# A change to a kernel

A Trainium2 kernel in raw Bass. Each change is traced through the code before it is run; then its result is given, and at the end why.

## The inputs

From the reference program:

~~~python
kernel_name = 'mk_macaron_d1_jaxref_r4_a535d3'
~~~

The reference program's inputs, by name, type and shape:

~~~text
L0_attn_x: float32 [1, 4096, 256]
L0_attn_WQ: float32 [16, 16, 256]
L0_attn_WK: float32 [16, 16, 256]
L0_attn_WV: float32 [16, 16, 256]
L0_attn_WO: float32 [16, 256, 16]
L0_ffn_W_exp: float32 [256, 1024]
L0_ffn_b_exp: float32 [1024]
L0_ffn_up_weights: float32 [10, 512, 2, 2]
L0_ffn_up_bias: float32 [1024]
L0_ffn_down_weights: float32 [10, 512, 2, 2]
L0_ffn_W_con: float32 [1024, 256]
L0_ffn_b_con: float32 [256]
L0_ffn_down_bias: float32 [256]
~~~

## The kernel

This version passes the check below. Parts that the changes do not touch are left out, as marked.

~~~python
import concourse.bass as bass
from concourse import mybir
from contextlib import ExitStack
f32 = mybir.dt.float32
f32r = mybir.dt.float32r
i32 = mybir.dt.int32
bf16 = mybir.dt.bfloat16
ALU = mybir.AluOpType
ACT = mybir.ActivationFunctionType
AX = mybir.AxisListType
S, D, H, DH = 4096, 256, 16, 16
HID, STAGES = 1024, 10
P = 128
TILE = 512
NT = S // TILE
NB = S // P
BT = TILE // P
DK = D // P
HB = HID // P
INNER = 7
DV = DH + 1
# ... lines 22 to 27 left out
EPS = 1e-5
RSQRT_BITS = 0x5F3759DF
ORDER = [5, 4, 3, 2, 1, 0, 6, 7]
RANK = {j: ORDER.index(j) for j in ORDER}
CH = [(j, c) for j in ORDER for c in range(j, -1, -1)]
NCH = len(CH)
LAST = {j: max(n for n, (a, _) in enumerate(CH) if a == j) for j in range(NT)}
NMX = NCH * BT
AHEAD = 23
UNITS = [(j, c, k) for j, c in CH for k in range(BT)]
NU = len(UNITS)
# ... lines 39 to 47 stand in the diff
       for j in range(NT)]
MX0_START = [sum(len(m) for m in MX0[:j]) for j in range(NT)]
H_AHEAD = 7
# ... lines 51 to 56 stand in the diff
MAX_BANKS = (4, 5, 7, 3)
O_BANK = 6
def w_offset(s):
    return 2 * HB * (2 ** s - 1)
def place(j):
    return (j + 2) % NT
W_LEN = w_offset(INNER)
MU_ORDER = (0, 2, 1, 3)
def program(nc, x, w_exp_t, up_w, outer, down_w, w_con, b_con, down_b, wq, wk, wv, wo, out):
    ctx = ExitStack()
    with ctx:
        def sb(name, shape, dt=f32):
            return ctx.enter_context(nc.sbuf_tensor(name, shape, dt))
        def sem(name):
            return ctx.enter_context(nc.semaphore(name))
        X = sb("X", [P, NB, D])
        OA = sb("OA", [P, NB, D])
        V = sb("V", [P, NB, H, DV])
        KT = sb("KT", [P, S])
        QT = sb("QT", [P, S])
        PG = sb("PG", [P, HB, TILE])
        PB = [PG[:, i, :] for i in range(P_BUFFERS)]
        VH = sb("VH", [P, NB, DV])
        MU, MUL = sb("MU", [P, DK, HID]), sb("MUL", [P, DK, HID])
        MD = sb("MD", [P, HB, D])
        WQ, WK, WO = (sb(n, [P, DK, D]) for n in ("WQ", "WK", "WO"))
        XN = sb("XN", [P, BT, D])
        XTH, XTL = (sb(n, [P, DK, TILE]) for n in ("XTH", "XTL"))
        X2 = sb("X2", [P, PARTS, DK, TILE])
        X2H, X2L = X2[:, 0, :, :], X2[:, 1, :, :]
        W2 = sb("W2", [P, PARTS, 3, DK, D])
# ... lines 88 to 92 left out
        OS3 = sb("OS3", [P, O_BUFFERS, P])
        OS = [OS3[:, i, :] for i in range(O_BUFFERS)]
        MASK = sb("MASK", [P, TILE + 3 * P], bf16)
# ... lines 96 to 108 left out
        MXP = sb("MXP", [P, NB, NT])
        NEGM = sb("NEGM", [P, NB // 2])
        MP = sb("MP", [P, 2, PARTS, NB // 2])
        MT = [sb(f"MT{i}", [P, Q32]) for i in range(2)]
        PS = ctx.enter_context(nc.psum_tensor("PS", [P, 8 * 512], f32))
        def bank(b, n=512):
            return PS[:, b * 512:b * 512 + n]
        def tr_bank(seq):
            return 4 if seq == seq_f2(0) else 0
        def y_bank(b, y=None):
            return bank((4 if y == Y_W0 else 6) + b % 2, D)
# ... lines 120 to 123 left out
        def turn_bank(kind, i):
            return 2 + TURNS.index((kind, i)) % 2
        def before_in_bank(kind, i):
            n = TURNS.index((kind, i))
            return TURNS[n - 2] if n >= 2 else None
        GH, GL = (t[:, :].rearrange("p (b t) -> p b t", b=HB) for t in (KT, QT))
        MDH = W2[:, :, :, :, :].rearrange("p a w k d -> p (a w k d)")[:, 0:HB * D].rearrange("p (b d) -> p b d", b=HB)
        MDL = X2[:, :, :, :].rearrange("p a k t -> p (a k t)").rearrange("p (b d) -> p b d", b=HB)
        CK, CQ, NK, NQ = KT[0:NEXT, :], QT[0:NEXT, :], KT[NEXT:P, :], QT[NEXT:P, :]
        oa = OA[:, :, :].rearrange("p a b -> p (a b)")
        vv = V[:, :, :, :].rearrange("p a b c -> p (a b c)")
# ... lines 135 to 140 stand in the diff
            return dict(w=w, a=[t[:, a:a + HID], t[:, a + HID:a + 2 * HID]])
        FOLD_A = 2 * HB * (D + 1)
        FU, FD = fold_scratch(oa), fold_scratch(vv)
        V_TAIL = NB * H * DV - DK * D
        WV = vv[:, V_TAIL:V_TAIL + DK * D].rearrange("p (k d) -> p k d", k=DK)
        BW = D + 1
        WE = g_[:, 0:HB * BW].rearrange("p (b d) -> p b d", b=HB)
        WC = MD
        T0 = oa[:, 0:HB * BW].rearrange("p (b d) -> p b d", b=HB)
        T1 = oa[:, HB * BW:2 * HB * BW].rearrange("p (b d) -> p b d", b=HB)
        TT = oa[:, FOLD_A + HID:FOLD_A + HID + HB * BW].rearrange("p (b d) -> p b d", b=HB)
        AT = oa[:, FOLD_A:FOLD_A + HID]
        def wc_block(b):
            return WC[:, b, :]
        o_parts = nc.dram_tensor("o_parts", [H, Q32, S], f32).ap()
        scratch = {n: nc.dram_tensor(f"{n}_parts", [PARTS, H * DH, S], f32).ap() for n in "qk"}
        const_rdy, dve_seq, pool_seq = sem("const_rdy"), sem("dve_seq"), sem("pool_seq")
        in_up, in_down = ([sem(f"{n}{s}") for s in range(INNER)] for n in ("in_up", "in_down"))
        in_we, in_wc, in_d, in_proj, in_bias = (
            sem(n) for n in ("in_we", "in_wc", "in_d", "in_proj", "in_bias"))
        x_in = [sem(f"x_in{t}") for t in range(NT)]
        a_up, a_down = sem("a_up"), sem("a_down")
        fold_ps, mix_a, mix_v, mu_ps, mu_ev, mu_low, xt_high = (
            sem(n) for n in ("fold_ps", "mix_a", "mix_v", "mu_ps", "mu_ev", "mu_low", "xt_high"))
        at_ps, at_ev, md_ps, md_ev, gb_rdy, ob_rdy = (
            sem(n) for n in ("at_ps", "at_ev", "md_ps", "md_ev", "gb_rdy", "ob_rdy"))
        bns_done, ln_step, var_rdy, std_rdy = sem("bns_done"), sem("ln_step"), sem("var_rdy"), sem("std_rdy")
        xn_rdy, tr_ps, xt_rdy, xb_rdy = sem("xn_rdy"), sem("tr_ps"), sem("xt_rdy"), sem("xb_rdy")
        ot_rdy, x2_half = sem("ot_rdy"), sem("x2_half")
        w_high, w_low, x2_high, x2_rdy = sem("w_high"), sem("w_low"), sem("x2_high"), sem("x2_rdy")
        os_out = [sem(f"os_out{i}") for i in range(O_BUFFERS)]
        ld_o = [sem(f"ld_o{i}") for i in range(2)]
        h_ps, gelu_done, y_ps, y_ev = sem("h_ps"), sem("gelu_done"), sem("y_ps"), sem("y_ev")
        qk_ps, hi_done, parts_done = (
            sem(n) for n in ("qk_ps", "hi_done", "parts_done"))
        parts_out = [sem(f"parts_out{i}") for i in range(4)]
        v_ps, v_ev = sem("v_ps"), sem("v_ev")
        att_init = sem("att_init")
        ld_ck, ld_cq, ld_nk, ld_nq = ([sem(f"ld_{n}{t}") for t in range(NT)] for n in ("ck", "cq", "nk", "nq"))
# ... lines 180 to 185 stand in the diff
        mdh_rdy, mdl_rdy, gl_rdy = sem("mdh_rdy"), sem("mdl_rdy"), sem("gl_rdy")
        passed = [sem(f"passed_{e}") for e in ("pool", "dve", "pe", "sp")]
        FREE_Y, FREE_H, FREE_QK, FREE_V, FREE_MX = 2, 4, 4, 2, 2
        def seq_f(t):
            return 2 * t - 1 if t else 0
        def seq_p(t):
            return 2 * t + 2 if t < NT - 1 else 2 * NT - 1
        def seq_f2(k):
            return 2 * NT + k
        def tile_at(k):
            return ORDER[k]
# ... lines 197 to 209 left out
        def pair(late, place):
            k = ("h5", "qk", "h7", "v").index(place)
# ... lines 212 to 234 left out
        def mix_steps(down):
            order = (9, 8, 7) if down else (7, 8, 9)
            wt = DD if down else DU
            for k, s in enumerate(order):
                t = 2 ** (s - INNER)
                for b in range(HB):
                    bit = (b // t) & 1
                    pb = (b // (2 * t)) * t + b % t
                    ia, ib = (bit, 2 + bit) if down else (2 * bit, 2 * bit + 1)
                    yield k, b, b & ~t, b | t, wt[:, s - INNER, pb, ia:ia + 1], wt[:, s - INNER, pb, ib:ib + 1]
        def mix_src(down, k, b):
            if k == 0:
                return wc_block(b) if down else bank(b, BW)
            w = D if down else BW
            return (T0, T1)[k % 2][:, b, 0:w]
# ... lines 250 to 256 stand in the diff
            h, i = divmod(u, NU)
            return h, i // BT, *UNITS[i]
        def group_units(g):
            return range(GROUP * g, min(GROUP * (g + 1), UNIT_N))
# ... lines 261 to 277 stand in the diff
                LAST[ORDER[FIRST_ROWS - 1]] + 1) * BT
            return [h * NU + m - MX_AHEAD for m in range(first, last) if h * NU + m >= MX_AHEAD]
        def split_group(i):
            return split_items(i)[-1] // GROUP + 1
        def splits_in(g):
            return [(i, k) for i in range(1, 2 * H) for k in range(4) if split_group(i) + k // GROUP == g]
        LAST_BANKS = [(MX_UNITS + i) % S_BANKS for i in range(S_BANKS)] + [MAX_BANKS[3], MAX_BANKS[2]]
        def s_bank(u):
            return u % S_BANKS if u < MX_UNITS else LAST_BANKS[(u - MX_UNITS) % len(LAST_BANKS)]
        def mx_bank(u):
            return MAX_BANKS[u % len(MAX_BANKS)]
# ... lines 289 to 299 left out
        def _(sp):
            for w in range(4):
                sp.sem_inc(parts_out[w], 16)
            for s in range(0, INNER, 2):
                inner_weights(sp, up_w, FU["w"], s, in_up[s])
            for t in range(NT):
                sp.dma_start(X[:, t * BT:(t + 1) * BT, :], x_v[t]).then_inc(x_in[t], 16)
# ... lines 307 to 316 left out
            def load_k(kt, h, c, sig):
                ts, hs = slice(c * TILE, (c + 1) * TILE), slice(h * DH, (h + 1) * DH)
                sp.dma_start(kt[0:2 * DH, ts], scratch["k"][0:2, hs, ts]).then_inc(sig, 16)
                sp.dma_start(kt[2 * DH:3 * DH, ts], scratch["k"][0:1, hs, ts]).then_inc(sig, 16)
            def load_q(qt, h, j, sig):
                ts, hs = slice(j * TILE, (j + 1) * TILE), slice(h * DH, (h + 1) * DH)
                to = slice(place(j) * TILE, (place(j) + 1) * TILE)
                sp.dma_start(qt[0:2 * DH, to], scratch["q"][0:1, hs, ts].to_broadcast([2, DH, TILE])).then_inc(sig, 16)
                sp.dma_start(qt[2 * DH:3 * DH, to], scratch["q"][1:2, hs, ts]).then_inc(sig, 16)
            def load_m(i):
# ... lines 327 to 330 left out
                for to, sig in ((CQ, m_ld[g]), (NQ, m_ld_n[g])) if i >= 2 * (H - 1) else ((CQ, m_ld[g]),):
                    rows = to[SC:SM, c0:c0 + S // 2].rearrange("a (b q t) -> a b q t", b=half, q=BT)
                    for q in range(BT):
                        sp.dma_start(rows[:, :, q, :], MT[g][q * Q32:(q + 1) * Q32, :]).then_inc(sig, 16)
            def store_sums(h, j):
                q = h * NT + RANK[j]
                sp.wait_ge(os_ev, q + 1)
                sp.dma_start(o_parts[h, :, j * TILE:(j + 1) * TILE].rearrange("v (b t) -> b v t", b=BT),
                             OS[q % O_BUFFERS][:, :]).then_inc(os_out[q % O_BUFFERS], 16)
            def load_sums(k):
                j = tile_at(k)
                q = (H - 1) * NT + k
                sp.wait_ge(os_out[q % O_BUFFERS], 16 * (q // O_BUFFERS + 1))
                if k >= 2:
                    sp.wait_ge(ot_rdy, k - 1)
                ts = slice(j * TILE, (j + 1) * TILE)
                for i in range(DK):
                    hs = slice(i * P // DH, (i + 1) * P // DH)
                    sp.dma_start(OT[k % 2][:, i, :], o_parts[hs, 0:DH, ts]).then_inc(ld_o[k % 2], 16)
                    sp.dma_start(SUMS[k % 2][:, i, :], o_parts[hs, DH:DV, ts].to_broadcast([P // DH, DH, TILE])
                                 ).then_inc(ld_o[k % 2], 16)
            def store_part(t, w):
                part = PART_AT[w]
                sp.wait_ge(parts_done, t * 4 + w + 1 + FREE_QK)
                dst = scratch["q" if part < 2 else "k"][:, (part % 2) * P:(part % 2 + 1) * P, t * TILE:(t + 1) * TILE]
                sp.dma_start(dst.rearrange("a p t -> p a t"), SP3[w][:, :, :]
                             ).then_inc(parts_out[w], 16)
            for t in range(NT):
# ... lines 359 to 362 left out
                if t == 0:
                    sp.wait_ge(att_init, 1)
                sp.wait_ge(parts_out[0], 16 * (t + 2))
# ... lines 366 to 368 left out
                sp.wait_ge(parts_out[1], 16 * (t + 2))
                load_k(NK, 0, t, ld_nk[t])
                load_k(CK, 0, t, ld_ck[t])
            for w in (2, 3):
                sp.wait_ge(parts_out[w], 16 * (NT + 1))
            def split_slot(i):
                return (split_group(i) + 2) * GROUP // BT - 2
            for s in range(-AHEAD, H * NCH + 3):
# ... lines 377 to 381 left out
                if j == NT - 1 or c == 0:
                    sp.wait_ge(mx_ps, max(h * NMX + BT * (n + 1), AHEAD * BT))
# ... lines 384 to 399 left out
                for h, j in tile_ended(s - 3):
                    if h == H - 1 and RANK[j] < 2:
                        load_sums(RANK[j])
            out_v = out.rearrange("(t b p) d -> t p b d", p=P, b=BT)
            for k in range(NT):
# ... lines 405 to 408 left out
                sp.dma_start(out_v[t], X[:, tile_blocks(t), :]).then_inc(out_done, 16)
# ... lines 410 to 414 left out
        def _(pool):
# ... lines 416 to 424 left out
            nc.gpsimd.affine_select(out=MASK[:, :], in_=MASK[:, :], compare_op=ALU.is_ge, fill=-1e30, base=3 * P,
                                    pattern=[[-1, TILE + 3 * P]], channel_multiplier=1).then_inc(const_rdy, 1)
# ... lines 427 to 430 left out
            nc.gpsimd.memset(CK[NEXT // 2:NEXT, :], 1.0).then_inc(att_init, 1)
            pool.wait_ge(att_init, 1)
            inner_product(nc.gpsimd, FD, link, in_down)
            pool.sem_inc(a_down, 1)
            def add_bias(t, n):
                pool.wait_ge(xn_rdy, n + 1)
                nc.gpsimd.tensor_tensor(X[:, tile_blocks(t), :], X[:, tile_blocks(t), :],
                                        OB[:, :].unsqueeze(1).to_broadcast([P, BT, D]), ALU.add).then_inc(xb_rdy, 1)
# ... lines 439 to 441 left out
            def copy_v(h, c):
                if h:
                    pool.wait_ge(pv_done, (h - 1) * NU + (CH.index((NT - 1, c)) + 1) * BT)
                    pool.sem_inc(passed[0], 1)
                nc.gpsimd.tensor_copy(VH[:, c * BT:(c + 1) * BT, :],
                                      V[:, c * BT:(c + 1) * BT, h, :]).then_inc(vh_rdy[c], 1)
            def mask(u):
                _, _, j, c, kb = unit(u)
                if j == c:
                    pool.wait_ge(exp_done, u + 1)
                    pool.sem_inc(passed[0], 1)
# ... lines 453 to 458 stand in the diff
                    if j == NT - 1 and k == BT - 1 and h < H - 1:
                        copy_v(h + 1, c)
            pool.wait_ge(v_ev, NT * BT + FREE_V)
            for c in ORDER:
                copy_v(0, c)
# ... lines 464 to 469 stand in the diff
                    pool.wait_ge(gelu_done, (k + NT) * HB + b + 1 + FREE_H)
                    nc.gpsimd.tensor_tensor(GL[:, b, :].bitcast(f32r), G[:, b, :], GH[:, b, :], ALU.subtract
                                            ).then_inc(gl_rdy, 1)
            for k in range(NT):
                add_bias(tile_at(k), k + 2 * NT)
                low_hidden(k)
        @block.scalar
        def _(act):
            act.sem_inc(gelu_done, FREE_H)
            act.sem_inc(v_ev, FREE_V)
            for s in range(1, INNER, 2):
# ... lines 481 to 487 left out
            def mix_a_side(down, stages, blocks=range(HB)):
                for k, b, ia, ib, wa, wb in mix_steps(down):
# ... lines 490 to 495 left out
                    nc.scalar.activation(TT[:, b, 0:D if down else BW], mix_src(down, k, ia), ACT.Copy,
# ... lines 497 to 500 left out
            for n, i in enumerate(MU_ORDER):
                act.wait_ge(mu_ps, n + 1)
                nc.scalar.activation(MU[:, i // 2, (i % 2) * 512:(i % 2 + 1) * 512].bitcast(f32r), bank(2 + n), ACT.Copy
                                     ).then_inc(mu_ev, 1)
            def gelus(n, y, blocks=range(HB)):
                act.wait_ge(y_ps, y * BT + 1)
                for b in blocks:
                    act.wait_ge(h_ps, n * HB + b + 1)
                    src = bank(turn_bank("h", n * HB + b) if isinstance(n, int) and n < NT else 2 + b % 4)
# ... lines 510 to 515 left out
            def take_md():
                for i in range(2):
                    act.wait_ge(at_ps, i + 1)
                    nc.scalar.activation(AT[:, i * 512:(i + 1) * 512], bank(6 + i), ACT.Copy).then_inc(at_ev, 1)
                for i in range(4):
                    act.wait_ge(md_ps, i + 1)
                    nc.scalar.activation(MD[:, 2 * i:2 * i + 2, :].rearrange("p a b -> p (a b)"), bank(5 + i % 3), ACT.Copy,
                                         scale=0.5).then_inc(md_ev, 1)
            def high_weights():
                act.wait_ge(in_proj, 64)
                for i, w in enumerate((WQ, WK, WV)):
                    nc.scalar.activation(WH[:, i, :, :].bitcast(f32r), w[:, :, :], ACT.Copy
                                         ).then_inc(w_high, 1)
            def high_parts(t):
                for w in range(4):
                    act.wait_ge(parts_out[w], t * 16 + 16)
                    act.wait_ge(qk_ps, t * 4 + w + 1)
                    nc.scalar.activation(SP3[w][:, 0, :].bitcast(f32r), bank(turn_bank("qk", t * 4 + w)), ACT.Copy).then_inc(hi_done, 1)
            def take_v(t, blocks=range(BT)):
                for b in blocks:
                    act.wait_ge(v_ps, t * BT + b + 1)
                    nc.scalar.activation(V[:, t * BT + b, :, 0:DH],
                                         y_bank(b).rearrange("p (h v) -> p h v", v=DH), ACT.Copy
                                         ).then_inc(v_ev, 1)
            for t in range(NT + 1):
                if t == NT:
# ... lines 542 to 547 left out
                    nc.scalar.activation(X2H[:, 1, :].bitcast(f32r), bank(1), ACT.Copy).then_inc(x2_half, 1)
# ... lines 549 to 556 left out
                elif t < NT:
# ... lines 558 to 563 left out
                    take_md()
                    high_weights()
                    std(1, slice(0, NB - 2 * BT))
                    nc.scalar.activation(SQRT_FIRST[:, :], ident[:, 0:1], ACT.Gelu)
                if t and t != NT - 1:
                    take_v(t - 1)
            def exponential(u):
                _, _, j, c, k = unit(u)
                q0 = P * k if j == c else 0
                if u >= P_BUFFERS:
                    act.wait_ge(pv_done, u - P_BUFFERS + 1)
# ... lines 575 to 591 stand in the diff
                if k:
                    act.wait_ge(gl_rdy, k * HB)
                gelus(k + NT, y_f2(k) - 1)
                std(k + NT + 3, slice(0, BT))
            act.wait_ge(gl_rdy, (NT - 1) * HB)
            gelus(2 * NT - 1, Y_LAST)
        @block.vector
        def _(dve):
            seq = [0]
            def link(ins):
                seq[0] += 1
# ... lines 603 to 606 left out
            dve.sem_inc(mx_red, FREE_MX)
            nc.vector.memset(MXP[:, :, :], -3e38)
            inner_product(nc.vector, FU, link, in_up)
            dve.sem_inc(a_up, 1)
            def stats(t, b):
                nc.vector.bn_stats(BNS[:, block_at(t, b), :].rearrange("p o s -> p (o s)"),
                                   X[:, block_at(t, b), :].rearrange("p o d -> p (o d)")).then_inc(bns_done, 1)
# ... lines 614 to 619 left out
            def finish_stats(k, cols, w, done, before_std=None, here=False):
# ... lines 621 to 623 left out
                L = [LN[:, i, 0:w] for i in range(4)]
                me, mo = BNS[:, cols, 1], BNS[:, cols, 4]
                ve, vo = BNS[:, cols, 2], BNS[:, cols, 5]
                dve.wait_ge(bns_done, done)
                nc.vector.tensor_tensor(L[0], me, mo, ALU.add)
                step(nc.vector.tensor_tensor(L[1], me, mo, ALU.subtract), 1)
                nc.vector.tensor_scalar(MEAN[:, cols], L[0], 0.5, None, ALU.mult)
                step(nc.vector.tensor_tensor(L[2], L[1], L[1], ALU.mult), 2)
                step(nc.vector.tensor_tensor(L[0], ve, vo, ALU.add), 3)
                step(nc.vector.tensor_scalar(L[1], L[0], 1.0 / D, EPS, ALU.mult, ALU.add), 4)
                nc.vector.scalar_tensor_tensor(L[2], L[2], 0.25, L[1], ALU.mult, ALU.add).then_inc(var_rdy, 1)
                if before_std:
                    before_std()
                if here:
# ... lines 638 to 640 left out
                    link(nc.vector.tensor_scalar(r.bitcast(i32), r.bitcast(i32), -1, RSQRT_BITS, ALU.mult, ALU.add))
                    for n in range(3):
                        link(nc.vector.tensor_tensor(L[0], r, r, ALU.mult))
                        link(nc.vector.scalar_tensor_tensor(L[1], L[0], -0.5, v, ALU.mult, ALU.mult))
                        last = nc.vector.scalar_tensor_tensor(r, L[1], 1.5, r, ALU.add, ALU.mult)
                        if n < 2:
                            link(last)
                    step(last, 5)
# ... lines 649 to 652 left out
            def normalize(dst, t, before):
                if before is not None:
                    dve.wait_ge(tr_ps, before)
                for b in range(BT):
                    last = nc.vector.tensor_scalar(
                        dst[:, b, :], X[:, block_at(t, b), :].rearrange("p o d -> p (o d)"),
                        MEAN[:, block_at(t, b)], RSTD[:, block_at(t, b)], ALU.subtract, ALU.mult)
                last.then_inc(xn_rdy, 1)
            def mix_v_side(down, stages, blocks=range(HB)):
                for i, (k, b, ia, ib, wa, wb) in enumerate(mix_steps(down)):
# ... lines 663 to 667 left out
                    nc.vector.scalar_tensor_tensor(mix_dst(down, k, b), mix_src(down, k, ib), wb,
                                                   TT[:, b, 0:D if down else BW], ALU.mult, ALU.add
# ... lines 670 to 674 left out
            def take_transposed_parts(t, seq):
                dve.wait_ge(tr_ps, seq + 1)
                b = tr_bank(seq) * 512
                src = PS[:, b:b + DK * 512].rearrange("p (k t) -> p k t", k=DK)
                nc.vector.tensor_copy(XTH[:, :, :].bitcast(f32r), src).then_inc(xt_high, 1)
                dve.wait_ge(xt_high, t + 1)
                nc.vector.tensor_tensor(XTL[:, :, :].bitcast(f32r), src, XTH[:, :, :], ALU.subtract
# ... lines 682 to 687 left out
            def projected_parts(t):
                dve.wait_ge(tr_ps, seq_p(t) + 1)
                src = PS[:, 0:DK * 512].rearrange("p (k t) -> p k t", k=DK)
                nc.vector.tensor_copy(X2H[:, :, :].bitcast(f32r), src).then_inc(x2_high, 1)
                dve.wait_ge(x2_high, t + 1)
                nc.vector.tensor_tensor(X2L[:, :, :].bitcast(f32r), src, X2H[:, :, :], ALU.subtract
                                        ).then_inc(xt_rdy, 1)
            def projected_parts_last(t):
                dve.wait_ge(tr_ps, seq_p(t) + 1)
                nc.vector.tensor_copy(X2H[:, 0, :].bitcast(f32r), bank(0)).then_inc(x2_high, 1)
                dve.wait_ge(x2_high, t + 1)
                nc.vector.tensor_tensor(X2L[:, 0, :].bitcast(f32r), bank(0), X2H[:, 0, :], ALU.subtract
                                        ).then_inc(x2_rdy, 1)
                dve.wait_ge(x2_half, 1)
                nc.vector.tensor_tensor(X2L[:, 1, :].bitcast(f32r), bank(1), X2H[:, 1, :], ALU.subtract
                                        ).then_inc(xt_rdy, 1)
            def low_projections():
                for i, w in enumerate((WQ, WK, WV)):
                    dve.wait_ge(w_high, i + 1)
                    nc.vector.tensor_tensor(WL[:, i, :, :].bitcast(f32r), w[:, :, :], WH[:, i, :, :], ALU.subtract
                                            ).then_inc(w_low, 1)
            def low_weights():
                for n, i in enumerate(MU_ORDER):
                    cols = slice((i % 2) * 512, (i % 2 + 1) * 512)
                    dve.wait_ge(mu_ev, n + 1)
                    nc.vector.tensor_tensor(MUL[:, i // 2, cols].bitcast(f32r), bank(2 + n), MU[:, i // 2, cols],
                                            ALU.subtract).then_inc(mu_low, 1)
            def split_step(g, grp, k):
                i = 2 * g + grp
                nb = NB // 2
# ... lines 718 to 724 stand in the diff
                else:
                    dve.wait_ge(m_step, i * 3 + k)
                    if k == 1:
                        ins = nc.vector.tensor_copy(mp[0].bitcast(f32r), r)
                    elif k == 2:
                        ins = nc.vector.tensor_tensor(mp[1].bitcast(f32r), r, mp[0], ALU.subtract)
                    else:
                        ins = nc.vector.transpose(MT[grp][:, :], MP[:, grp, :, :].rearrange("p a b -> p (a b)"))
                ins.then_inc(m_step if k < 3 else mt_ev, 1)
            def residual_block(t, y, b, beside=()):
# ... lines 735 to 737 left out
                xb = X[:, block_at(t, b), :].rearrange("p o d -> p (o d)")
                nc.vector.tensor_tensor(xb, y_bank(b, y), xb, ALU.add).then_inc(y_ev, 1)
# ... lines 740 to 743 left out
            def low_parts(t, beside):
                for w in range(4):
                    u = t * 4 + w
                    dve.wait_ge(hi_done, u + 1)
                    nc.vector.tensor_tensor(SP3[w][:, 1, :].bitcast(f32r), bank(turn_bank("qk", u)), SP3[w][:, 0, :],
                                            ALU.subtract).then_inc(parts_done, 1)
# ... lines 750 to 752 left out
            def maximum0(j, i):
                n, qs = MX0[j][i]
                maximum(MX0_START[j] + i, n, qs)
            def maximum(seq, n, qs, b=None):
                j, c = CH[n]
                b = 4 + qs % 2 if b is None else b
                dve.wait_ge(mx_ps, seq + 1)
                dst = MXP[:, BT * place(j) + qs, c:c + 1]
                if j == c:
                    w = (qs + 1) * P
                    s = bank(b, w)
                    dve.sem_inc(passed[1], 1)
                    nc.vector.tensor_tensor_reduce(out=s, in0=s, in1=MASK[:, 3 * P - qs * P:3 * P - qs * P + w],
                                                   scale=1.0, scalar=-3e38, op0=ALU.add, op1=ALU.max,
                                                   accum_out=dst).then_inc(mx_red, 1)
                else:
                    nc.vector.tensor_reduce(dst, bank(b), AX.X, ALU.max).then_inc(mx_red, 1)
            for t in range(NT + 1):
                late, soon = mx0_beside(t)
                if t == 0:
                    low_weights()
                    dve.wait_ge(mix_v, 3 * HB)
                    nc.vector.tensor_tensor(GB[:, :], T1[:, :, D], UB, ALU.add).then_inc(gb_rdy, 1)
# ... lines 776 to 780 left out
                    link(nc.vector.tensor_tensor(OB[:, :], OB[:, :], OB2[:, :], ALU.add))
# ... lines 782 to 790 left out
                elif t:
# ... lines 792 to 794 left out
                if t == NT:
                    dve.wait_ge(mx_red, MX_AHEAD + FREE_MX)
                    link(nc.vector.tensor_scalar(MXP[:, :, :], MXP[:, :, :], 0.5, None, ALU.mult))
# ... lines 798 to 811 left out
                if t < NT:
# ... lines 813 to 815 left out
                    for b in range(BT):
                        beside = beside_y(late, soon, t, b)
                        residual_block(t, t, b, beside[:2] if b == BT - 1 else beside)
                        if t:
                            dve.wait_ge(y_ev, t * BT + b + 1 + FREE_Y)
                            stats(t, b)
                        if t == 0 and b == 1:
                            finish_stats(1, slice(2 * BT, NB), NB - 2 * BT, NB)
                            low_projections()
                            dve.wait_ge(at_ps, 2)
                            dve.wait_ge(w_low, 3)
                            nc.vector.memset(V[:, :, :, DH:DV], 1.0)
# ... lines 828 to 838 stand in the diff
                        split_step(*divmod(i, 2), k)
            def scaled(k):
                dve.wait_ge(ld_o[k % 2], 16 * 2 * DK * (k // 2 + 1))
                ot, sums = OT[k % 2], SUMS[k % 2]
                link(nc.vector.reciprocal(sums[:, :, :], sums[:, :, :]))
                nc.vector.tensor_tensor(XT2B[:, :, :], ot[:, :, :], sums[:, :, :], ALU.mult).then_inc(ot_rdy, 1)
            def projected(k, y):
                t = tile_at(k)
                for b in range(BT):
                    residual_block(t, y, b)
                residual_stats(t, y)
# ... lines 850 to 855 left out
            nc.vector.tensor_tensor(MDL.bitcast(f32r), MD[:, :, :], MDH, ALU.subtract).then_inc(mdl_rdy, 1)
# ... lines 857 to 871 left out
        def _(pe):
            mm = nc.tensor.matmul
# ... lines 874 to 877 left out
            for b in range(HB):
                mm(bank(b, BW), AU[:, b * P:(b + 1) * P], WE[:, b, :], start=True, stop=True).then_inc(fold_ps, 1)
            pe.wait_ge(mix_v, HB)
            def transposes(src, src_rdy, n, seq):
# ... lines 882 to 884 left out
                for k in range(DK):
                    for b in range(BT):
                        last = nc.tensor.transpose(bank(tr_bank(seq) + k)[:, b * P:(b + 1) * P],
                                                   src[:, b, k * P:(k + 1) * P], ident[:, :])
                last.then_inc(tr_ps, 1)
            def turn_free(kind, i):
                before = before_in_bank(kind, i)
                if before and before[0] == "h":
                    pe.wait_ge(gelu_done, before[1] + 1 + FREE_H)
                elif before:
                    pe.wait_ge(parts_done, before[1] + 1 + FREE_QK)
            def fold_down():
                pe.wait_ge(a_down, 1)
                for i in range(2):
                    for k in range(4):
                        b = 4 * i + k
                        last = nc.tensor.transpose(PS[:, (6 + i) * 512 + k * P:(6 + i) * 512 + (k + 1) * P],
                                                   AD[:, b * P:(b + 1) * P], ident[:, :])
                    last.then_inc(at_ps, 1)
                pe.wait_ge(at_ev, 2)
                pe.wait_ge(mix_v, 6 * HB)
                for i in range(4):
                    if i == 3:
                        pe.wait_ge(md_ev, 1)
                    for k in range(2):
                        b = 2 * i + k
                        last = mm(bank(5 + i % 3)[:, k * D:(k + 1) * D], AT[:, b * P:(b + 1) * P],
                                  T1[:, b, 0:D], start=True, stop=True)
                    last.then_inc(md_ps, 1)
            def up_block(b, dst, beside=()):
                for k in range(DK):
                    for w, x in ((MU, XTH), (MU, XTL), (MUL, XTH)):
                        last = mm(dst, w[:, k, b * P:(b + 1) * P].bitcast(f32r), x[:, k, :].bitcast(f32r),
                                  start=(k == 0 and x is XTH and w is MU), stop=(k == DK - 1 and w is MUL))
                    if k < DK - 1:
                        for item in beside:
                            maximum0(*item)
                last.then_inc(h_ps, 1)
            def v_blocks(t, behind_v, beside=()):
                pe.wait_ge(xt_rdy, seq_p(t) + 1)
                for b in range(BT):
# ... lines 926 to 930 left out
                    elif b < 2:
# ... lines 932 to 935 left out
                    for k in range(DK):
                        high, low = WH[:, 2, k, :], WL[:, 2, k, :]
                        for i, (x, wt) in enumerate(((X2H, high), (X2H, low), (X2L, high))):
                            last = mm(y_bank(b), x[:, k, cols].bitcast(f32r), wt.bitcast(f32r),
                                      start=(k == 0 and i == 0), stop=(k == DK - 1 and i == 2))
                    last.then_inc(v_ps, 1)
            def y_block(b, lhs, rhs, nk, beside=(), y=None):
                for k in range(nk):
                    last = mm(y_bank(b, y), lhs[:, k, b * P:(b + 1) * P], rhs[:, k, :],
# ... lines 945 to 948 left out
                last.then_inc(y_ps, 1)
            def maximum0(j, i):
# ... lines 951 to 954 left out
                pe.wait_ge(mx_red, seq + 1)
                n, qs = MX0[j][i]
                maximum(seq, n, qs, 4 + qs % 2, QT[:, :], KT[:, :], P)
            def maximum(seq, n, qs, b, q=NQ, k=NK, rows=SC):
                j, c = CH[n]
                w = (qs + 1) * P if j == c else TILE
                mm(bank(b, w), q[0:rows, (BT * place(j) + qs) * P:(BT * place(j) + qs + 1) * P].bitcast(f32r),
                   k[0:rows, c * TILE:c * TILE + w].bitcast(f32r), start=True, stop=True).then_inc(mx_ps, 1)
            def bank_free(u):
                before = u - len(MAX_BANKS)
                if u < 2:
# ... lines 966 to 973 stand in the diff
                for k in range(4):
                    last = nc.tensor.transpose(bank(2 + n)[:, k * P:(k + 1) * P],
                                               T1[:, (i % 2) * 4 + k, (i // 2) * P:(i // 2 + 1) * P], ident[:, :])
                last.then_inc(mu_ps, 1)
            for t in range(NT + 1):
                late, soon = mx0_beside(t)
                if t < NT:
                    pe.wait_ge(xt_rdy, seq_f(t) + 1)
                    for b in range(H_AHEAD):
                        if t and b == H_AHEAD - 2:
                            transposes(XN2A, xn_rdy, seq_p(t - 1), seq_p(t - 1))
# ... lines 985 to 987 left out
                        up_block(b, bank(turn_bank("h", t * HB + b)), pair(late, "h5") if b == H_AHEAD - 1 else ())
# ... lines 989 to 992 left out
                if t:
# ... lines 994 to 1000 left out
                    for w in range(4):
# ... lines 1002 to 1005 left out
                        for k in range(DK):
# ... lines 1007 to 1009 left out
                            for i, (wt, x) in enumerate(((high, X2H), (high, X2L), (low, X2H))):
                                last = mm(bank(turn_bank("qk", u)), wt.bitcast(f32r), x[:, k, :].bitcast(f32r),
                                          start=(k == 0 and i == 0), stop=(k == DK - 1 and i == 2))
                        last.then_inc(qk_ps, 1)
# ... lines 1014 to 1016 left out
                if t < NT:
                    for b in range(H_AHEAD, HB):
                        turn_free("h", t * HB + b)
                        up_block(b, bank(turn_bank("h", t * HB + b)), pair(late, "h7") if b == HB - 1 else ())
# ... lines 1021 to 1026 left out
                if t < NT:
# ... lines 1028 to 1030 left out
                    for b in range(BT):
                        if b < 2 and 0 < t < NT - 1:
                            pe.wait_ge(v_ev, (t - 1) * BT + b + 3 + FREE_V)
                        elif b < 2 and t == NT - 1:
# ... lines 1035 to 1042 left out
            pe.wait_ge(att_init, 1)
            pe.wait_ge(const_rdy, 2)
            def scores(u):
                h, n, j, c, k = unit(u)
# ... lines 1047 to 1054 left out
                alone = u >= MX_UNITS
                if u == MX_UNITS:
                    pe.wait_ge(m_ld_n[0], 16 * BT)
                if alone and k == 0 and c == j and j == ORDER[FIRST_ROWS]:
                    pe.wait_ge(m_ld_n[1], 16 * BT)
                if u == MX_UNITS + S_BANKS:
                    pe.wait_ge(mx_red, H * NMX + FREE_MX)
                elif u >= MX_UNITS + len(LAST_BANKS):
                    pe.wait_ge(exp_done, u - len(LAST_BANKS) + 1)
                elif u >= S_BANKS and s_bank(u) < S_BANKS:
                    pe.wait_ge(exp_done, u - S_BANKS + 1)
                kb = c * BT + k
                kt, qt = (NK, NQ) if alone and u % 2 else (CK, CQ)
                mm(bank(s_bank(u))[:, q0:TILE], kt[0:SM, kb * P:(kb + 1) * P].bitcast(f32r),
                   qt[0:SM, place(j) * TILE + q0:(place(j) + 1) * TILE].bitcast(f32r),
# ... lines 1070 to 1085 stand in the diff
            def y_blocks(y, blocks, lhs, rhs, nk):
                for b in blocks:
                    pe.wait_ge(y_ev, y * BT + b + 1)
                    y_block(b, lhs, rhs, nk, y=y)
            def ahead_maximum(u):
                if u < MX_UNITS:
                    h, n, j, c, qs = unit(max_item(u))
                    if qs == 0 and c == j:
                        pe.wait_ge(ld_nq[j], h * SLICE + SLICE)
                    if qs == 0 and n == K_FIRST[c]:
                        pe.wait_ge(ld_nk[c], h * SLICE + SLICE)
                    bank_free(u)
                    maximum(max_item(u), n, qs, mx_bank(u))
            for g in range(GROUP_N):
                for u in group_units(g):
                    scores(u)
# ... lines 1102 to 1108 stand in the diff
                    if last_head == WO_AT[b]:
                        if b == 0:
                            pe.wait_ge(mx_red, H * NMX + FREE_MX)
                            pe.wait_ge(ot_rdy, 1)
                        y_blocks(Y_W0, (b,), XT2B, WO, DK)
                if last_head == XT_AT:
                    transposes(XN, xn_rdy, 2 * NT, seq_f2(0))
            def y2_blocks(k, y, blocks):
                for b in blocks:
                    pe.wait_ge(y_ev, y * BT + b + 1)
                    cols = slice(b * P, (b + 1) * P)
                    for i in range(HB):
                        if b == 0:
                            pe.wait_ge(gl_rdy, k * HB + i + 1)
                        for w, g in ((MDH, GH), (MDL, GH), (MDH, GL)):
                            last = mm(y_bank(b, y), g[:, i, cols].bitcast(f32r), w[:, i, :].bitcast(f32r),
                                      start=(i == 0 and w is MDH and g is GH), stop=(i == HB - 1 and g is GL))
                    last.then_inc(y_ps, 1)
            def up2(k):
                pe.wait_ge(xt_rdy, seq_f2(k) + 1)
                for b in range(HB):
                    pe.wait_ge(gelu_done, (k + NT) * HB + b + 1)
                    up_block(b, bank(2 + b % 4))
            pe.wait_ge(exp_done, UNIT_N)
            pe.wait_ge(os_ev, H * NT)
            for k in range(NT - 1):
                up2(k)
                pe.wait_ge(ot_rdy, k + 2)
                y_blocks(y_w(k + 1), range(BT), XT2B, WO, DK)
# ... lines 1138 to 1181 left out
~~~

## The check

Each version is built for the chip and then run in the instruction-level simulator with its race detector on. The run must end, and the outputs must be finite and agree with the reference within bounds. A version can fail by a data race, a semaphore race, a deadlock, NaN or inf, wrong values, a read of memory that it has not written, or a refusal by the build. The simulator fills memory that was never written with NaN and refuses most reads of bytes that still belong to an earlier tile.

## Change 1, to the kernel above

~~~diff
--- before.py
+++ after.py
@@ -39,9 +39,13 @@
 UNIT_N = H * NU
 GROUP = 3
 GROUP_N = UNIT_N // GROUP + 1
-VALUES_BEHIND = 3
+VALUES_BEHIND = GROUP
+FINAL_BEHIND = 3
 S_BANKS = 3
 P_BUFFERS = 8
+C_BUFFERS = 6
+FOLD_WIDTHS = (256,)
+FOLD_STEPS = 3 * len(FOLD_WIDTHS) - 1
 K_FIRST = {c: min(n for n, (_, a) in enumerate(CH) if a == c) for c in range(NT)}
 FIRST_ROWS = 4
 MX0 = [[(CH.index((j, c)), qs) for c in range(j, -1, -1) for qs in range(BT) if CH.index((j, c)) < AHEAD]
@@ -51,6 +55,7 @@
 MX0_FIRST = (BT - 1) * BT
 LAST_LEFT = len(MX0[NT - 2]) - 4
 SLICE = 2 * 16
+COPIED = frozenset(m for m in range(NU) if m % 12 == 1)
 WO_AT, XT_AT = (24, 25, 26, 28), 37
 O_BUFFERS = 3
 Q32 = 32
@@ -135,6 +140,7 @@
         g_ = G[:, :, :].rearrange("p a b -> p (a b)")
         def wide(i):
             return oa[:, i * DK * TILE:(i + 1) * DK * TILE].rearrange("p (k t) -> p k t", k=DK)
+        COPY = [oa[:, 5 * DK * TILE + i * TILE:5 * DK * TILE + (i + 1) * TILE] for i in range(C_BUFFERS)]
         OT, SUMS, XT2B = [wide(i) for i in range(2)], [wide(2 + i) for i in range(2)], wide(4)
         def fold_scratch(t):
             w, a = t[:, 0:W_LEN], FOLD_A
@@ -180,6 +186,7 @@
         m_ld = [sem("m_ld0"), sem("m_ld1")]
         m_ld_n = [sem("m_ld_n0"), sem("m_ld_n1")]
         st_ps, exp_done, masked, pv_done = sem("st_ps"), sem("exp_done"), sem("masked"), sem("pv_done")
+        mx_copied, fold_step, mx_folded = sem("mx_copied"), sem("fold_step"), sem("mx_folded")
         vh_rdy = [sem(f"vh_rdy{t}") for t in range(NT)]
         mx_ps, mx_red, m_step, mt_ev = (sem(n) for n in ("mx_ps", "mx_red", "m_step", "mt_ev"))
         os_ev, out_done = sem("os_ev"), sem("out_done")
@@ -250,7 +257,8 @@
         def mix_dst(down, k, b):
             w = D if down else BW
             return (T1, T0)[k % 2][:, b, 0:w]
-        O_SUM = bank(O_BANK, P)
+        def o_sum(q):
+            return bank(O_BANK)[:, q % 2 * P:(q % 2 + 1) * P]
         MX_AHEAD = AHEAD * BT
         MX_UNITS = UNIT_N - MX_AHEAD
         def unit(u):
@@ -261,17 +269,26 @@
         def ends_tile(u):
             _, _, _, c, k = unit(u)
             return c == 0 and k == BT - 1
-        VALUES_IN, first = [], 0
-        for g in range(GROUP_N):
-            last = min(GROUP * (g + 1) - VALUES_BEHIND, UNIT_N) if g < GROUP_N - 1 else UNIT_N
-            stop = next((u + 1 for u in range(first, last) if ends_tile(u)), last)
-            VALUES_IN.append(range(first, stop))
-            first = stop
+        def values_in(g):
+            return range(max(GROUP * g - VALUES_BEHIND, 0), GROUP * g)
         def tile_ended(n):
             h, n = divmod(n, NCH)
             return [(h, j) for j in range(NT) if 0 <= h < H and LAST[j] == n]
         def max_item(u):
             return u + MX_AHEAD
+        def copied(u):
+            _, _, j, c, _ = unit(max_item(u))
+            return NU // 4 <= u < MX_UNITS and j != c and max_item(u) % NU in COPIED
+        def items_in(g):
+            return [u for u in group_units(g) if u < MX_UNITS]
+        def finals_in(g):
+            return [u for u in items_in(g - FINAL_BEHIND) if copied(u)] if g >= FINAL_BEHIND else []
+        COPY_N = {u: n for n, u in enumerate(u for u in range(MX_UNITS) if copied(u))}
+        COPIES = list(COPY_N)
+        RED_N = {}
+        for g in range(GROUP_N):
+            for u in finals_in(g) + [u for u in items_in(g) if not copied(u)]:
+                RED_N[u] = MX_AHEAD + FREE_MX + len(RED_N) + 1
         def split_items(i):
             h, grp = divmod(i, 2)
             first, last = (LAST[ORDER[FIRST_ROWS - 1]] + 1) * BT if grp else 0, NU if grp else (
@@ -453,6 +470,23 @@
                     tri = PB[u % P_BUFFERS][:, kb * P:(kb + 1) * P]
                     nc.gpsimd.affine_select(out=tri, in_=tri, compare_op=ALU.is_ge, fill=0.0, base=0,
                                             pattern=[[1, P]], channel_multiplier=-1).then_inc(masked, 1)
+            def fold(u):
+                n = COPY_N[u]
+                c = COPY[n % C_BUFFERS]
+                pool.wait_ge(mx_copied, n + 1)
+                steps = FOLD_STEPS * n
+                for k, w in enumerate(FOLD_WIDTHS):
+                    done = steps + 3 * k
+                    d = c[:, w:2 * w]
+                    nc.gpsimd.tensor_tensor(d, d, c[:, 0:w], ALU.subtract).then_inc(fold_step, 1)
+                    pool.wait_ge(fold_step, done + 1)
+                    nc.gpsimd.tensor_scalar(d, d, 0.0, None, ALU.max).then_inc(fold_step, 1)
+                    pool.wait_ge(fold_step, done + 2)
+                    last = nc.gpsimd.tensor_tensor(c[:, 0:w], d, c[:, 0:w], ALU.add)
+                    if w != FOLD_WIDTHS[-1]:
+                        last.then_inc(fold_step, 1)
+                        pool.wait_ge(fold_step, done + 3)
+                last.then_inc(mx_folded, 1)
             def copies_v_in(g):
                 for u in group_units(g - 2) if g >= 2 else ():
                     h, _, j, c, k = unit(u)
@@ -464,6 +498,9 @@
             for g in range(GROUP_N):
                 for u in group_units(g):
                     mask(u)
+                for u in items_in(g):
+                    if copied(u):
+                        fold(u)
                 copies_v_in(g)
             def low_hidden(k):
                 for b in range(HB):
@@ -575,17 +612,29 @@
                 act.wait_ge(st_ps, u + 1)
                 nc.scalar.activation(PB[u % P_BUFFERS][:, q0:TILE], bank(s_bank(u))[:, q0:TILE],
                                      ACT.Exp, scale=1.0 / DH ** 0.5).then_inc(exp_done, 1)
+            def copy_maxima(u):
+                n = COPY_N[u]
+                if n == 0:
+                    for w in range(4):
+                        act.wait_ge(parts_out[w], 16 * (NT + 1))
+                if n >= C_BUFFERS:
+                    act.wait_ge(mx_red, RED_N[COPIES[n - C_BUFFERS]])
+                act.wait_ge(mx_ps, max_item(u) + 1)
+                nc.scalar.activation(COPY[n % C_BUFFERS], bank(mx_bank(u)), ACT.Copy).then_inc(mx_copied, 1)
             def take_sums(u):
                 h, _, j, _, _ = unit(u)
                 act.wait_ge(pv_done, u + 1)
                 q = h * NT + RANK[j]
                 if q >= O_BUFFERS:
                     act.wait_ge(os_out[q % O_BUFFERS], 16 * (q // O_BUFFERS))
-                nc.scalar.activation(OS[q % O_BUFFERS][:, :], O_SUM, ACT.Copy).then_inc(os_ev, 1)
+                nc.scalar.activation(OS[q % O_BUFFERS][:, :], o_sum(q), ACT.Copy).then_inc(os_ev, 1)
             for g in range(GROUP_N):
                 for u in group_units(g):
                     exponential(u)
-                for u in VALUES_IN[g]:
+                for u in items_in(g):
+                    if copied(u):
+                        copy_maxima(u)
+                for u in values_in(g):
                     if ends_tile(u):
                         take_sums(u)
             for k in range(NT - 1):
@@ -718,7 +767,7 @@
                 r = NEGM[:, :]
                 mp = [MP[:, grp, a, :] for a in range(PARTS)]
                 if k == 0:
-                    ready = split_items(i)[-1] + 1 + MX_AHEAD + FREE_MX if i else MX_AHEAD + FREE_MX
+                    ready = max(RED_N[u] for u in split_items(i)) if i else MX_AHEAD + FREE_MX
                     dve.wait_ge(mx_red, ready)
                     ins = nc.vector.tensor_reduce(r, MXP[:, (1 - grp) * nb:(2 - grp) * nb, :], AX.X, ALU.max,
                                                   negate=True)
@@ -828,11 +877,18 @@
                     if t == 0:
                         residual_stats(t, t)
             dve.wait_ge(v_ev, NT * BT + FREE_V)
-            nc.vector.memset(O_SUM, 0.0).then_inc(att_init, 1)
+            nc.vector.memset(bank(O_BANK, 2 * P), 0.0).then_inc(att_init, 1)
+            def final_maximum(u):
+                _, n, j, c, qs = unit(max_item(u))
+                dve.wait_ge(mx_folded, COPY_N[u] + 1)
+                nc.vector.tensor_reduce(MXP[:, BT * place(j) + qs, c:c + 1], COPY[COPY_N[u] % C_BUFFERS][:, 0:FOLD_WIDTHS[-1]],
+                                        AX.X, ALU.max).then_inc(mx_red, 1)
             for g in range(GROUP_N):
+                for u in finals_in(g):
+                    final_maximum(u)
                 steps = splits_in(g)
                 for u in group_units(g):
-                    if u < MX_UNITS:
+                    if u < MX_UNITS and not copied(u):
                         _, n, _, _, qs = unit(max_item(u))
                         maximum(max_item(u), n, qs, mx_bank(u))
                     for i, k in steps[u % GROUP:u % GROUP + 1]:
@@ -966,8 +1022,10 @@
                     pe.wait_ge(mx_red, MX_AHEAD - 1 + u + FREE_MX)
                 elif u == 2:
                     pe.wait_ge(v_ev, NT * BT + FREE_V)
+                elif before >= 0 and copied(before):
+                    pe.wait_ge(mx_copied, COPY_N[before] + 1)
                 elif before >= 0:
-                    pe.wait_ge(mx_red, max_item(before) + 1 + FREE_MX)
+                    pe.wait_ge(mx_red, RED_N[before])
             transposes(XN, xn_rdy, seq_f(0), seq_f(0))
             for n, i in enumerate(MU_ORDER):
                 pe.wait_ge(mix_v, 2 * HB + 4 * (i % 2) + 4)
@@ -1070,16 +1128,17 @@
                    start=True, stop=True).then_inc(st_ps, 1)
             def values(u):
                 h, n, j, c, kb = unit(u)
+                q = h * NT + RANK[j]
                 if j == c:
-                    if kb == 0:
-                        pe.wait_ge(os_ev, h * NT + RANK[j])
+                    if kb == 0 and q >= 2:
+                        pe.wait_ge(os_ev, q - 1)
                     pe.wait_ge(masked, (h * NT + RANK[j]) * BT + kb + 1)
                 else:
                     pe.wait_ge(exp_done, u + 1)
                 if n == K_FIRST[c] and kb == 0:
                     pe.wait_ge(vh_rdy[c], h + 1)
                 for qs in range(kb if j == c else 0, BT):
-                    last = mm(O_SUM[qs * Q32:qs * Q32 + DV, :], VH[:, c * BT + kb, :],
+                    last = mm(o_sum(q)[qs * Q32:qs * Q32 + DV, :], VH[:, c * BT + kb, :],
                               PB[u % P_BUFFERS][:, qs * P:(qs + 1) * P],
                               start=(j == c and kb == 0), stop=(c == 0 and kb == (qs if j == c else BT - 1)))
                 last.then_inc(pv_done, 1)
@@ -1102,7 +1161,7 @@
                     ahead_maximum(u)
                 if g == 1:
                     pe.wait_ge(att_init, 2)
-                for u in VALUES_IN[g]:
+                for u in values_in(g):
                     values(u)
                 last_head = g - (H - 1) * NU // GROUP
                 for b in range(BT):
~~~

### Trace

1. Hunks in order.
 - Constants: VALUES_BEHIND = GROUP, FINAL_BEHIND = 3, C_BUFFERS = 6, one fold width of 256, FOLD_STEPS = 2.
 - COPIED holds the m in 0..143 with m % 12 == 1.
 - COPY is six 512-column slices of `oa`.
 - Semaphores mx_copied, fold_step and mx_folded are new.
 - O_SUM becomes `o_sum(q)`, two 128-column halves of bank 6.
 - VALUES_IN becomes values_in(g). Added are copied, items_in, finals_in, COPY_N and RED_N.
 - Pool gains fold, ACT gains copy_maxima, and DVE gains final_maximum.
 - The split wait, bank_free, the os_ev wait and the memset are rewritten.

2. Does values_in cover every unit once? UNIT_N = 16*144 = 2304 and GROUP_N = 769. g=0 is empty, g=1 gives 0..2, g=9 gives 24..26, and g=768 gives 2301..2303. All units are covered. exp(3g+2) waits `pv_done` 3g-5, which is unit 3g-6, and values_in(g-1) contains it. No cycle there.

3. Does COPY fit? 5*2*512 = 5120, plus 6*512 = 3072, gives 8192 = NB*D. XT2B is wide(4), columns 4096..5119, so the two are disjoint. The first copy waits for every parts_out at 16*9 = 144, which is the 16 preset plus eight stores. Other aliases of `oa` in the left-out lines are not visible.

4. Which items are copied? CH indices 0-5 belong to j=5, 6-10 to j=4, 11-14 to j=3, 15-17 to j=2, 18-19 to j=1, 20 to j=0, 21-27 to j=6 and 28-35 to j=7. m = 1, 25, 61, 73 and 85 are diagonal and drop out. That leaves m = 13, 37, 49, 97, 109, 121 and 133. The first with u >= 36 is m=133, u=41.

5. Does RED_N match the DVE order? In each group the code runs finals_in(g), then the uncopied items, and the RED_N loop does the same. It starts at 92 + 2 + 1. The last item is 2211 in group 737, and its finals slot is group 740 < 769. The total reaches 2304 + 2, as the late waits expect.

6. Can the split wait on DVE for a final that DVE issues later? For grp 1 the last m is 143: u=51, group 17, split_group 18. The latest copied item before it is m=133, u=41, group 13, with its final in group 16. For grp 0 the last m is 71: u=123, group 41, split_group 42. m=61 is diagonal, and m=49 comes well earlier. Each final precedes its split, and each head shifts everything by 48 groups. This closes on `ready = max(RED_N[u] ...)` already being passed.

7. Does the fold order hold? ACT waits mx_ps, then increments mx_copied. Pool waits mx_copied n+1 and subtracts into d. It waits fold_step 2n+1 and applies max, then waits 2n+2 and adds. The next n starts at 2n+2, so the counts agree. The Trainium skill's GPSIMD page asks for a completion wait where another core's bytes are read. Each dependent step has one, and all operands are SBUF. DVE waits mx_folded, and buffer reuse waits on RED_N of copy n-6. The sum (b-a)+ + a is a rounded maximum, used only as an exponent shift.

8. Is the maxima bank released properly? u=45 reuses the bank of before=41 and waits mx_copied 1. ACT copies it in group 13 after exp 39..41, whose scores PE has already issued. At u=2215 PE waits for all reductions. Remaining finals need only Pool and ACT work of groups up to 737, so DVE can reach group 740. No deadlock.

9. What orders the two halves of bank 6? Formerly PE waited `os_ev, h * NT + RANK[j]`, so ACT had finished reading the previous tile. Now it is `if kb == 0 and q >= 2: pe.wait_ge(os_ev, q - 1)`. Tile q=1 waits for nothing on os_ev, and tile 2 only for the read of tile 0. Byte overlap is therefore excluded: tile 2 reuses half 0 after os_ev 1.

10. Is ACT's read of one half ordered against PE's write of the other? Tile 0 has 24 units and ends at u=23. Tile 1 holds 24..43 and ends at u=43. values_in(15) is 42, 43, 44. PE issues values(43), whose increment releases take_sums(43). It then issues values(44), the first of tile 2, at once.
 - values(44) waits os_ev >= 1 (tile 0's read) and masked 2*4+0+1 = 9.
 - mask(44) needs exp_done 45, and exp(44) is in ACT's group 14, before take_sums(43) in group 15.
 - K_FIRST may add a vh_rdy wait, which does not depend on this ACT copy.
 
 So ACT reads bank 6 columns 128..255 on all four quadrants for q=1 while PE may write columns 0..127 in the same quadrants. Nothing orders the two.

11. Could another wait order them at tile 0/1? u=23 is in values_in(8) and u=24 in values_in(9). PE's scores 27..29 wait exp_done 25..27. ACT makes those in group 8 ahead of take_sums(23). bank_free waits on DVE there. masked for 24 follows exp(24), also before the copy. Unordered here too, and already at the first tile boundary.

12. Does column separation help? The PSUM page of the Trainium skill says a TensorE write and a ScalarE read on one bank × 32-partition quadrant collide even at disjoint columns, and the hardware does not arbitrate. The outputs at rows qs*32 to qs*32+16 touch every quadrant that the copy of all 128 partitions reads. The conflict is real.

13. Is the accumulation itself sound? Tile q's matmuls are all issued before tile q+1's `start`, so clearing the bits of the bank spoils no open group. The finished half keeps its data. The memset covers 256 columns before att_init 2. Values would be right apart from the conflict.

14. Weighing. Buffer reuse, counts, splits and folds close. The one fault is the weakened os_ev wait, with two halves in a single PSUM bank. It leaves PE's write and ACT's copy unordered at tile boundaries from the first onward. The forecast is a PSUM bank conflict, reported as a data race. The doubt is whether the detector judges by bank or only by bytes.

Verdict before the run: it fails with a data race (chance of passing: 30 in 100).

### Result

The version failed with a data race.

~~~text
PsumBankConflict: PSUM bank conflict (core 0): PE WRITE(PS) and the earlier Activation READ(PS) both use PSUM bank 6, partitions 0-31, and nothing orders them: the earlier instruction is Activation instruction #225 and engine PE is only synchronized with Activation instructions through #224.
Prior Instruction I-5841 : ACT Activation wait:S[pv_done]>=24 out=[dt.float32@OS3_set:[[384, 128], [1, 128]]] in=[dt.float32@PS_set+3072:[[4096, 128], [1, 128]], 0, 1, 0] func=ActivationFunctionType.Copy  update:S[os_ev]++1
Current Instruction I-22185 :  PE Matmult wait:S[masked]>=5 out=[dt.float32@PS_set+3200:[[4096, 17], [1, 128]]] in=[dt.float32@PG_set:[[4096, 128], [1, 128]], dt.float32@VH_set+272:[[544, 128], [1, 17]]] start_tensor_calc=True stop_tensor_calc=False tile_size=(128, 32) tile_position=(0, 0) 
~~~

## Trying a fix

Step 11 found this pair: Activation #225 is `take_sums(23)`, reading `PS_set+3072`; the PE write at `PS_set+3200` with `masked>=5` is `values(24)`. Bank 6 is shared. `os_ev` must reach `q`; `S_BANKS` and `MAX_BANKS` leave no other bank for a half.

~~~diff
--- before.py
+++ after.py
@@ -1131,6 +1131,6 @@
                 q = h * NT + RANK[j]
                 if j == c:
-                    if kb == 0 and q >= 2:
-                        pe.wait_ge(os_ev, q - 1)
+                    if kb == 0:
+                        pe.wait_ge(os_ev, q)
                     pe.wait_ge(masked, (h * NT + RANK[j]) * BT + kb + 1)
                 else:
~~~

Every tile's first matmul now follows the previous tile's copy, so bank 6 has one user at a time. The risk is a cycle inside one group: `values(44)` waits for `take_sums(43)`. That copy needs exponentials 45 to 47, whose scores PE issued earlier, and maxima of the same group, also issued. An older `os_out` store should be past. Hidden faults in the fold path or in unprinted aliases of `oa` remain the main doubt. Chance of passing: 82 in 100.

The patched version passed the check.

The run confirms that the restored wait clears the conflict and that the cycle weighed in the forecast does not arise; the patched version was not run on a chip. The patch cures the fault. It gives up starting a tile's sums beside the previous tile's copy, so the two halves of `o_sum(q)` now buy no overlap, while copying and folding stay. "An older `os_out` store should be past" guessed at left-out SP lines. For `take_sums(43)` itself q is 1, below `O_BUFFERS`, so it has no `os_out` wait, and group 15 has no copied item, so no maxima stand before it on ACT.

## Why change 1 failed

The rule that decides is the Trainium skill's PSUM page: a TensorE write and a ScalarE read on one bank × 32-partition quadrant collide even at disjoint columns. Splitting the columns keeps the bytes of the two tiles apart, but not their use of the bank. Before the change, `pe.wait_ge(os_ev, h * NT + RANK[j])` held each tile's first matmul until ACT had copied the tile before.

A chip could be harmed too: the page reports status 1004 and wrong data for the colliding reader if the two overlap in time. Not run on a chip.

The trace in hindsight. The forecast was right. Step 11 decided it, with step 12 supplying the bank rule. It named the tile 0/1 boundary, the exact pair reported.

Step 5 is right that the last item is 2211 in group 737, but not that "its finals slot is group 740". Item 2211 has m = 143, and 143 % 12 = 11, so it is not copied and has no final. The last copied item is m = 133, u = 2201, group 733, with its final in group 736. For step 8, DVE therefore has to get only through group 737, where the last reduction stands. The verdict does not depend on this.

Step 10's possible `vh_rdy` wait does not arise: K_FIRST[3] is 2, and unit 44 has n = 11.

Step 3 left other aliases of `oa` open, in left-out lines; the patched version passed with `COPY` where it was. The doubt in step 14 is settled: for two engines in PSUM, the detector judges by bank and partitions, not by bytes.

To carry over. When two engines use different columns of one PSUM bank and quadrant, as with an accumulator double-buffered by columns, check that a wait orders their accesses. Disjoint columns do not replace that wait.
